# A change to a kernel

A Trainium2 kernel in raw Bass. Each change is traced through the code before it is run; then its result is given, and at the end why.

## The inputs

The reference program's inputs, by name, type and shape:

~~~text
x: float32 [4, 1024, 256]
ctx_1024: float32 [4, 77, 256]
_lenS2: int32 [4]
L0_attn_ln_w: float32 [256]
L0_attn_ln_b: float32 [256]
L0_attn_Wq: float32 [256, 256]
L0_attn_Wk: float32 [256, 256]
L0_attn_Wv: float32 [256, 512]
L0_attn_conv_q: float32 [256, 4]
L0_attn_conv_k: float32 [256, 4]
L0_attn_conv_v: float32 [512, 4]
L0_attn_Wb: float32 [256, 4]
L0_attn_Wa: float32 [256, 4]
L0_attn_A_log: float32 [4]
L0_attn_dt_bias: float32 [4]
L0_attn_Wg: float32 [256, 512]
L0_attn_norm_w: float32 [128]
L0_attn_Wo: float32 [512, 256]
L0_xattn_Wq: float32 [256, 1024]
L0_xattn_Wk: float32 [256, 1024]
L0_xattn_Wv: float32 [256, 1024]
L0_xattn_Wo: float32 [1024, 256]
L0_xattn_q_norm_w: float32 [64]
L0_xattn_k_norm_w: float32 [64]
L0_ffn_router_w: float32 [8, 256]
L0_ffn_gate_w: float32 [8, 256, 512]
L0_ffn_gate_b: float32 [8, 512]
L0_ffn_up_w: float32 [8, 256, 512]
L0_ffn_up_b: float32 [8, 512]
L0_ffn_down_w: float32 [8, 512, 256]
L0_ffn_down_b: float32 [8, 256]
~~~

## The kernel

This version passes the check below. Parts that the changes do not touch are left out, as marked.

~~~python
from contextlib import ExitStack, contextmanager
import numpy as np
import concourse.bass as bass
from concourse import mybir
P = 128
F32 = mybir.dt.float32
I32 = mybir.dt.int32
ALU = mybir.AluOpType
ACT = mybir.ActivationFunctionType
AX_X = mybir.AxisListType.X
BATCH, SEQ, D = 4, 1024, 256
KD = D // P
TILES = BATCH * SEQ // P
BLK = 4
# ... lines 15 to 19 left out
CHUNKS = SEQ // P
# ... lines 21 to 25 left out
XH, XD, CTX = 16, 64, 77
# ... lines 27 to 32 left out
HEAD_BLOCKS = BLOCKS - 3
HEAD = (HEAD_BLOCKS * BLK * P * 2 - NE * (P - 1)) // P
REGION = TILES + 1
SPARE = (NE * (P - 1) + NE * REGION + P - 1) // P
C_ID, C_LE, C_GT, C_GE, C_ONE = 0, P, 2 * P, 3 * P, 4 * P
# ... lines 38 to 59 left out
        at = C_LEV + n * HP // 2
# ... lines 61 to 77 left out
    def sem(name):
        taken.append(nc.alloc_semaphore(name=name))
        return taken[-1]
# ... lines 81 to 83 left out
def project_stage(nc, a, s):
    with ExitStack() as ctx:
        sb = lambda n, shape: ctx.enter_context(nc.sbuf_tensor(n, shape, F32))
        bank = lambda n: ctx.enter_context(nc.psum_tensor(n, [P, 512], F32))
        sem = ctx.enter_context(stage_semaphores(nc))
# ... lines 89 to 567 left out
def first_keys(sp, s):
    rows, steps, keys, landed = s["first"]
    for b in range(BATCH):
        load_keys(sp, s, b * CHUNKS, keys[:, b], landed[b])
def first_gates(queue, s, batches):
    rows, steps, keys, landed = s["first"]
    for b in batches:
        load_gates(queue, s, b * CHUNKS, rows[:, b], steps[:, b * H:(b + 1) * H], landed[b])
def load_keys(sp, s, tile, keys, landed):
    sp.dma_start(keys[:], s["qkvg"][tile, :, 0:2 * DK]).then_inc(landed, 16)
def load_gates(queue, s, tile, rows, step, landed):
    for k in range(2):
        queue.dma_start(rows[HP * k:HP * k + HP], s["cum"].rearrange("(n t r) j -> n r t j", t=2, r=2)[tile, k].unsqueeze(0)
                     .broadcast_to([HP, 2, P])).then_inc(landed, 16)
    queue.dma_start(step[:], s["step"].rearrange("(n k) j -> n k j", k=H)[tile].unsqueeze(0).broadcast_to([P, H, P])
                 ).then_inc(landed, 16)
def delta_stage(nc, a, s):
    with ExitStack() as ctx:
        sb = lambda n, shape: ctx.enter_context(nc.sbuf_tensor(n, shape, F32))
        sem = ctx.enter_context(stage_semaphores(nc))
        G, R, HALF = range(BATCH), range(2), range(2)
        per = lambda n, shape: [sb(f"{n}{b}", shape) for b in G]
# ... lines 590 to 604 left out
        PK, U, T = [of_batch(t) for t in PK_all], of_batch(U_all), of_batch(T_all)
# ... lines 606 to 613 left out
        even = sb("even", [P, 4 * ROW])
# ... lines 615 to 621 left out
        xr = per("xr", [P, D])
        w = per("w", [P, H, P])
        u = per("u", [P, H, P])
        S = per("S", [P, 2, HV])
# ... lines 626 to 630 left out
        x1t = per("x1t", [P, D])
# ... lines 632 to 637 left out
        cxT = U_all[:].rearrange("p u j -> p (u j)")[:, 0:KD * BATCH * CTX].rearrange("p (k b j) -> p k b j", k=KD, b=BATCH)
        k_sq = T_all[:].rearrange("p u j -> p (u j)")
        k_sb = [PK_all[b // 2][:].rearrange("p u j -> p (u j)")[:, b % 2 * XW:(b % 2 + 1) * XW] for b in G]
        v_some = qkT_all[:].rearrange("p u j -> p (u j)")
        v_rest = sb("vT3", [P, 2 * BATCH * CTX])
        vT = [(v_some[:, j * BATCH * CTX:(j + 1) * BATCH * CTX] if j < XJ - 2 else
               v_rest[:, (j - XJ + 2) * BATCH * CTX:(j - XJ + 3) * BATCH * CTX]) for j in range(XJ)]
        vw = [even[:, k * 2 * ROW:(k + 1) * 2 * ROW].rearrange("p (h d) -> p h d", d=D) for k in R]
# ... lines 646 to 649 left out
        ctx_len = ctx.enter_context(nc.sbuf_tensor("ctx_len", [P, BATCH], I32))
        len_f = sb("len_f", [P, BATCH])
        valid = sb("valid", [P, BATCH])
        madd = sb("madd3", [P, BATCH, CTX])
        blank = sb("blank3", [P, NE * REGION, ENT])
        M = [ctx.enter_context(nc.psum_tensor(f"psM{b}", [P, 512], F32)) for b in G]
        AB = [ctx.enter_context(nc.psum_tensor(f"psAB{k}", [P, 1024], F32)) for k in R]
        A = [AB[k][:, 0:512] for k in R]
        B = [AB[k][:, 512:1024] for k in R]
# ... lines 659 to 665 stand in the diff
                 "qq_half qq_done pq_done z_done z_sb y_done y_sb x_done x_sb uf_sb "
                 "z6_done z6_sb y6_done u12_sb ks_done w_done u_done u_sb o_done s_done sq_done rs_sd rs_done "
                 "og_done ogT_done ogT_sb wo_done x_sum st_done mv_done sd_done r_done sh_done x1_done").split()
        (set_up, base_step, base_done, diag_done, qkg_done, ke_done, E_done, qkT_done, qkT_sb, kk_half, kk_done, pk_done,
         qq_half, qq_done, pq_done, z_done, z_sb, y_done, y_sb, x_done, x_sb, uf_sb,
         z6_done, z6_sb, y6_done, u12_sb, ks_done, w_done, u_done, u_sb, o_done, s_done, sq_done, rs_sd, rs_done,
# ... lines 672 to 684 stand in the diff
        half = lambda k: slice(HP * k, HP * k + HP)
        at = lambda c, b: c * BATCH + b + 1
        LEVS, SLOTS = (4, 5), 16
        FIRST, SECOND = (0, 1), (2, 3)
        lat = lambda c, lev, b: (c * len(LEVS) + lev - LEVS[0]) * BATCH + b + 1
        Z_AT = {3: (4, FIRST), 4: (4, SECOND), 8: (5, G)}
        Y_AT = {6: (4, G), 9: (5, G)}
        X_AT = {7: (4, G), 10: (5, FIRST), 11: (5, SECOND)}
# ... lines 693 to 706 left out
        whole = at(CHUNKS - 1, BATCH - 1)
        def run(new, ready, tail, after=None, rest=None, context=None):
# ... lines 709 to 726 left out
        def _(sp):
            sp.dma_start(w_o[:], a["L0_attn_Wo"].rearrange("(h p) n -> p h n", p=P)).then_inc(weights_in, 16)
            sp.dma_start(norm_w[:], a["L0_attn_norm_w"].rearrange("(p a) -> p a", a=1)).then_inc(weights_in, 16)
            def load_values(b, c):
                sp.dma_start(vb[b][:], s["qkvg"][c + b * CHUNKS, :, 2 * DK:QKV]).then_inc(v_in[b], 16)
            def load_output_terms(b, c):
                sp.dma_start(gt[b][:], s["qkvg"][c + b * CHUNKS, :, QKV:QKV + DV]).then_inc(gx_in[b], 16)
                sp.dma_start(xr[b][:], a["x"].rearrange("b (c p) d -> b c p d", p=P)[b, c]).then_inc(gx_in[b], 16)
# ... lines 735 to 738 left out
            def diagonals_out(c, par):
                sp.wait_ge(pk_done, at(c, BATCH - 1))
# ... lines 741 to 758 left out
            def inverses_in(c, k):
                last, out, t, back = ((y6_done, u_out, U_all, u_in), (z6_done, t_out, T_all, t_in))[k]
                if c:
                    sp.wait_ge(last, at(c - 1, BATCH - 1))
# ... lines 763 to 803 left out
            def context(k):
                if k == 3 - SLOTS:
                    for b in G:
                        sp.wait_ge(qkg_done, at(CHUNKS - 1, b))
                        sp.wait_ge(ke_done, at(CHUNKS - 1, b))
# ... lines 809 to 813 left out
                    sp.dma_start(ctx_len[:], a["_lenS2"].rearrange("(a b) -> a b", a=1).broadcast_to([P, BATCH])
                                 ).then_inc(cw_in, 16)
                    for k, n in enumerate((a["L0_xattn_q_norm_w"], a["L0_xattn_k_norm_w"])):
                        for r in R:
# ... lines 818 to 821 left out
                if k == 2:
                    sp.wait_ge(madd_done, 1)
                    sp.dma_start(s["madd"].rearrange("b p c -> p b c"), madd[:]).then_inc(madd_out, 16)
                    sp.wait_ge(blank_set, NE + 3)
                    sp.dma_start(s["list"].rearrange("(p n) c -> p n c", p=P), blank[:]).then_inc(blank_out, 16)
                if k in TURNED_AT:
                    b = TURNED_AT[k]
                    sp.wait_ge(kT_sb, 2 * b + 2)
                    sp.dma_start(s["kT"][b], kT[b % 2]).then_inc(kT_out[b % 2], 16)
                if k in VW_OUT_AT:
                    b = VW_OUT_AT[k]
                    sp.wait_ge(vw_low, PAIRS * (b + 1))
# ... lines 834 to 844 stand in the diff
                pool.wait_ge(qk_in[b], c * 64 + 64)
                if c:
                    pool.wait_ge(pq_done, at(c, b) - BATCH)
                nc.gpsimd.tensor_tensor(
                    E[b][:].rearrange("p (r u) j -> p r u j", r=2),
                    gates(c, b)[:, G_BETA:G_BETA + H].rearrange("p (u r) -> p r u", r=2).unsqueeze(3).broadcast_to(
                        [P, 2, 2, P]),
                    ident.unsqueeze(1).unsqueeze(1).broadcast_to([P, 2, 2, P]), ALU.mult).then_inc(diag_done, 1)
# ... lines 853 to 867 left out
            def store(c, b):
                pool.wait_ge(x1_done, at(c, b))
                pool.dma_start(s["x1"][c + b * CHUNKS], x1t[b][:]).then_inc(x1_out[b], 16)
            def new(f, c, par):
                if f == 0 and c:
                    for b in G:
                        diagonal(c, b)
                if c == 0 and f == 3:
                    for b in G:
                        decayed(0, b, 0)
                    for b in G:
                        key_ends(0, b, 0)
                    nc.gpsimd.memset(eps[:], EPS).then_inc(set_up, 1)
                    for b in G:
                        nc.gpsimd.memset(S[b][:], 0.0).then_inc(set_up, 1)
                        for k in R:
                            nc.gpsimd.memset(UF[k][b][:], 0.0).then_inc(set_up, 1)
                if c and f % 4 == 3:
                    key_ends(c, f // 4, par)
                    decayed(c, f // 4, par)
            def tail(f, c, par, b):
                if f == 11:
                    store(c, b)
            for b in G:
                diagonal(0, b)
            for t in (U_all, T_all):
                nc.gpsimd.memset(t[:], 0.0).then_inc(zero_set, 1)
            def context(k):
                if k == 0:
                    nc.gpsimd.memset(blank[:], 0.0).then_inc(blank_set, 1)
                    pool.wait_ge(blank_set, 1)
                    for e in range(NE):
                        nc.gpsimd.tensor_scalar(blank[:, e * REGION:(e + 1) * REGION, 1],
                                                con[:, C_COL:C_COL + 1].broadcast_to([P, REGION]), float(NE),
                                                float(TILES * P + e * REGION), ALU.mult, ALU.add).then_inc(blank_set, 1)
                    nc.gpsimd.tensor_scalar(blank[:, :, 2], con[:, C_COL:C_COL + 1].broadcast_to([P, NE * REGION]), 0.0,
                                            None, ALU.add).then_inc(blank_set, 1)
                    pool.wait_ge(blank_set, NE + 2)
                    spare = blank[:, :, 1].rearrange("p (e n) -> p e n", e=NE)
                    nc.gpsimd.tensor_tensor(spare, spare, con[:, C_IOTA:C_IOTA + REGION].unsqueeze(1).broadcast_to(
                        [P, NE, REGION]), ALU.add).then_inc(blank_set, 1)
                if k in (8, 9):
# ... lines 910 to 917 stand in the diff
                def round_of(pair, k):
                    for t in range(2):
                        for b, r in ((pair[0], k), (pair[1], 1 - k)):
                            rows = half(r)
                            mm = pe.matmul(M[b][:, (2 * r + t) * P:(2 * r + t + 1) * P], qkT[b][rows, 2 + t, :],
                                           qkT[b][rows, 2 * w + t, :], start=True, stop=True)
# ... lines 924 to 930 left out
            def new(f, c, par):
                if f in (1, 2):
                    for b in (FIRST, SECOND)[f - 1]:
# ... lines 934 to 937 left out
                        for k in range(4):
                            mm = pe.transpose(M[b][:, k * P:(k + 1) * P], qk[b][:, k * P:(k + 1) * P], ident)
# ... lines 940 to 1009 left out
            def state_keys(c, par, b):
                q = b % 2
                if c == 0 and b == 0:
                    pe.wait_ge(weights_in, 32)
                    pe.wait_ge(set_up, 1 + 3 * BATCH)
# ... lines 1015 to 1081 left out
            def values(j):
                if j >= 2:
                    pe.wait_ge(vT_sb, j - 1)
# ... lines 1085 to 1088 left out
            def keys_turned(b):
                pe.wait_ge(k_scaled, b + 1)
                pe.wait_ge(*((kT_sb, 2 * b) if b else (k_out, 2 * BATCH)))
# ... lines 1092 to 1094 left out
                mm.then_inc(kT_done, 1)
            def values_out(t):
                b, m = divmod(t, PAIRS)
                if t == 0:
                    pe.wait_ge(vT_sb, XJ)
                elif t == PAIRS:
                    pe.wait_ge(kT_sb, 2 * BATCH)
                else:
                    pe.wait_ge(vw_low, t if t < PAIRS else t - 1)
                    pe.wait_ge(vw_high, t if t < PAIRS else t - 1)
# ... lines 1105 to 1110 left out
                mm.then_inc(vw_done, 1)
# ... lines 1112 to 1135 left out
        def _(act):
# ... lines 1137 to 1143 left out
            def ready(f, c, par):
                if f in X_AT:
                    lev, some = X_AT[f]
                    for b in some:
# ... lines 1148 to 1150 left out
                        else:
                            if c == 0 and b == 0:
                                act.wait_ge(weights_in, 32)
                                act.wait_ge(set_up, 1 + 3 * BATCH)
# ... lines 1155 to 1182 left out
            def deviations(c, b):
                act.wait_ge(mv_done, at(c, b))
                nc.scalar.activation(rstd[b][:], mv[b][:, 1:2], ACT.Sqrt, bias=eps[:, 0:1]).then_inc(sd_done, 1)
            def normed(c, b):
                act.wait_ge(sh_done, at(c, b))
                nc.scalar.activation(x1t[b][:], x1t[b][:], ACT.Identity, bias=shift[b][:, 0:1],
                                     scale=rstd[b][:, 0:1]).then_inc(x1_done, 1)
            def tail(f, c, par, b):
                if f == 1:
                    updates_out(c, b)
                if f == 2:
                    squares(c, b)
                if f == 6:
                    gated_out(c, b)
# ... lines 1197 to 1200 left out
            def context(k):
                if k == 0:
                    act.wait_ge(nw_done, 1)
                    for h in R:
# ... lines 1205 to 1208 left out
                if k in KEYS_AT:
                    b = KEYS_AT[k]
                    act.wait_ge(k_done, b + 1)
                    for h in R:
# ... lines 1213 to 1223 left out
                if k in TURNED_AT:
                    b = TURNED_AT[k]
                    act.wait_ge(kT_done, b + 1)
                    act.wait_ge(kT_set, 2)
                    if b >= 2:
                        act.wait_ge(kT_out[b % 2], 16)
                    for h in R:
                        for r in R:
                            rows = slice(r * XD, (r + 1) * XD)
# ... lines 1233 to 1235 left out
                        y.then_inc(kT_sb, 1)
                for t in VW_AT.get(k, ()):
                    b, m = divmod(t, PAIRS)
                    act.wait_ge(vw_done, t + 1)
                    if b >= 2 and m == 0:
                        act.wait_ge(vw_out[b % 2], 16)
                    nc.scalar.activation(vw[b % 2][0:CTX, 4 * m:4 * m + 3:2, :],
                                         vw_banks(t)[0][0:CTX, :].rearrange("p (k d) -> p k d", d=D), ACT.Copy
                                         ).then_inc(vw_low, 1)
            run(new, ready, tail, context=context)
        @block.vector
        def _(dve):
# ... lines 1248 to 1252 left out
            steps = [0]
            def link(ins):
                steps[0] += 1
                ins.then_inc(base_step, 1)
                dve.wait_ge(base_step, steps[0])
# ... lines 1258 to 1365 left out
            def residual(c, b):
                dve.wait_ge(wo_done, at(c, b))
                dve.wait_ge(gx_in[b], c * 32 + 32)
                if c:
                    dve.wait_ge(x1_out[b], c * 16)
# ... lines 1371 to 1373 left out
                nc.vector.bn_stats(stats[b][:], x1t[b][:]).then_inc(st_done, 1)
# ... lines 1375 to 1394 left out
            def context(k):
                if k == -2:
                    dve.wait_ge(cw_in, 16 * 6)
                    nc.vector.tensor_tensor(nw[:, 0:1], nw[:, 0:1], nw[:, 1:2], ALU.mult).then_inc(nw_done, 1)
                    nc.vector.tensor_scalar(len_f[:], ctx_len[:], 1.0, None, ALU.mult).then_inc(len_done, 1)
                    dve.wait_ge(len_done, 1)
                    nc.vector.tensor_tensor(valid[:], con[:, C_COL:C_COL + 1].broadcast_to([P, BATCH]), len_f[:], ALU.is_lt
                                            ).then_inc(valid_done, 1)
                    for b in G:
                        nc.vector.tensor_scalar(madd[:, b], con[:, C_IOTA:C_IOTA + CTX], len_f[:, b:b + 1], None, ALU.is_lt
                                                ).then_inc(m_half, 1)
                    dve.wait_ge(m_half, BATCH)
                    nc.vector.tensor_scalar(madd[:], madd[:], -1.0, 1e30, ALU.add, ALU.mult).then_inc(madd_done, 1)
                    dve.wait_ge(valid_done, 1)
                for j in VT_AT.get(k, ()):
                    dve.wait_ge(vT_done, j + 1)
                    nc.vector.tensor_copy(vT[j], M[2 + j % 2][:, 0:BATCH * CTX]).then_inc(vT_sb, 1)
# ... lines 1412 to 1416 left out
                if k in SCALED_AT:
# ... lines 1418 to 1425 left out
                    nc.vector.tensor_tensor(v, v, ss[b][0:CTX, :].unsqueeze(2).broadcast_to([CTX, XH, XD]), ALU.mult
                                            ).then_inc(k_scaled, 1)
                for t in VW_AT.get(k, ()):
                    b, m = divmod(t, PAIRS)
                    dve.wait_ge(vw_done, t + 1)
                    if b >= 2 and m == 0:
                        dve.wait_ge(vw_out[b % 2], 16)
                    nc.vector.tensor_copy(vw[b % 2][0:CTX, 4 * m + 1:4 * m + 4:2, :],
                                          vw_banks(t)[1][0:CTX, :].rearrange("p (k d) -> p k d", d=D)).then_inc(vw_high, 1)
            run(new, ready, tail, after, rest, context)
def cross_stage(nc, a, s):
    with ExitStack() as ctx:
        sb = lambda n, shape: ctx.enter_context(nc.sbuf_tensor(n, shape, F32))
        bank = lambda n: ctx.enter_context(nc.psum_tensor(n, [P, 512], F32))
        sem = ctx.enter_context(stage_semaphores(nc))
        T, R = range(BLK), range(2)
# ... lines 1442 to 1446 left out
        two = lambda n, shape: [sb(f"{n}{k}", shape) for k in R]
        x1_v = s["x1"].rearrange("(n t) p d -> n p t d", t=BLK)
# ... lines 1449 to 1451 left out
        late, last = s["late"][:], s["last"][:]
        QN, XN, WN, VN = XJ * BT, KD * BT, KD * XW, KCH * D
        w_q = last[:, QN:QN + WN].rearrange("p (c n) -> p c n", c=KD)
        w_r = sb("w_r", [P, KD, NE])
# ... lines 1456 to 1462 stand in the diff
        x1T = late[:, 2 * QN:2 * QN + XN].rearrange("p (c t) -> p c t", c=KD)
        qT = [r[:, 0:QN].rearrange("p (j t) -> p j t", j=XJ) for r in (late, last)]
        q2 = late[:, QN:2 * QN].rearrange("p (j t) -> p j t", j=XJ)
        ss = sb("ss4", [P, BT])
        rq = sb("rq", [P, BLK, XH])
        sc = two("sc", [P, KEYS])
        mx = two("mx", [P, XH])
        den = two("den", [P, XH])
        aT = two("aT", [P, KCH, P])
        x2t = sb("x2t", [P, BLK, D])
# ... lines 1473 to 1490 left out
        of = sb("of4", [P, FT, NE])
# ... lines 1492 to 1496 left out
        shift = sb("shift4", [P, BLK])
        S = [bank(f"xS{k}") for k in range(3)]
        TB = [bank(f"xT{k}") for k in R]
        Q, X, O = bank("xQ"), bank("xX"), bank("xO")
# ... lines 1501 to 1514 stand in the diff
        x = Experts(s, sem, x2_out, list_out, listed, at_done, row_bytes, row_idx,
                    xs=[cut(of_kT, 0, D), cut(of_kT, D, D), cut(of_kT, 2 * D, D), cut(of_aT[1], 0, D)],
                    xsT=[cut(of_kT, 3 * D, D), cut(of_aT[1], D, D)],
                    g=[cut(sc[0], q * FF, FF) for q in R], u=[cut(sc[1], q * FF, FF) for q in R],
                    hT=[cut(of_aT[0], q * FK * P, FK * P) for q in R], o=[cut(of_vw, q * D, D) for q in range(4)],
                    pG=S[0:2], pU=[S[2], TB[0]], pX=TB[1], pH=Q, pD=O)
        block = ctx.enter_context(nc.Block())
        ident = con[:, C_ID:C_ID + P]
# ... lines 1523 to 1525 left out
        SET_UP = 4 + 3 * BLK + NE + 1
        JOBS = {0: (3, 4, 5), 1: (6, 7), 2: (0,), 3: (1, 2)}
        TILE_N = BLOCKS * BLK
        def rows(c):
# ... lines 1530 to 1536 stand in the diff
                sp.dma_start(kT[k][:], s["kT"][b]).then_inc(kv_in, 16)
                sp.dma_start(madd[k][:], s["madd"][b]).then_inc(kv_in, 16)
# ... lines 1539 to 1550 stand in the diff
                sp.dma_start(y_v[n], x2t[:]).then_inc(x2_out, 16)
# ... lines 1552 to 1561 stand in the diff
                    load_kv(n // 2 + 1)
                if n:
                    store_x2(n - 1)
                if 1 <= n <= 4:
                    load_experts_early(sp, a, s, (2 * n - 2, 2 * n - 1))
# ... lines 1567 to 1575 left out
            sp.wait_ge(x2_out, 32 * BLOCKS)
        @block.gpsimd
        def _(pool):
            nc.gpsimd.memset(powers[:], -0.5).then_inc(set_up, 1)
            nc.gpsimd.memset(eps[:, 1:2], XD * EPS).then_inc(set_up, 1)
            nc.gpsimd.memset(ent[:], 0.0).then_inc(set_up, 1)
            nc.gpsimd.memset(ids[:], 0.0).then_inc(set_up, 1)
            pool.wait_ge(set_up, 4)
            for t in T:
                for k in R:
                    nc.gpsimd.tensor_scalar(ids[:, t, k, 1:2], con[:, C_COL:C_COL + 1],
                                            float(t * P), None, ALU.add).then_inc(set_up, 1)
                nc.gpsimd.tensor_scalar(ids[:, t, :, 2], con[:, C_COL:C_COL + 1].broadcast_to([P, 2]), float(t * P), None,
                                        ALU.add).then_inc(set_up, 1)
            for e in range(NE):
                nc.gpsimd.memset(cum[:, BLK, e:e + 1], float(e * REGION * P)).then_inc(set_up, 1)
# ... lines 1592 to 1597 stand in the diff
                            out=s["list"], out_offset=bass.IndirectOffsetOnAxis(ap=idx[:, k, t:t + 1], axis=0),
                            in_=ent[:, t, k, :], in_offset=None).then_inc(list_out, 16)
            def add_mask(g):
                b = g // BLK // 2
                v = heads(sc[g % 2][:])
                pool.wait_ge(kv_in, 64 * b + 64)
# ... lines 1604 to 1633 left out
                if 9 <= j < 9 + BLK:
                    listed_rows(BLOCKS - 1, (j - 9,))
            expert_gpsimd(nc, pool, x, s, between)
            pool.wait_ge(list_out, 16 * BLOCKS * BLK * 2)
# ... lines 1638 to 1650 stand in the diff
                    pe.wait_ge(x1T_sb, m * KD + KD)
                if m or j:
                    pe.wait_ge(q_sb, m * XJ + j)
                for c in range(KD):
                    mm = pe.matmul(Q[:], w_q[:, c, j * P:(j + 1) * P], x1T[:, c, :], start=c == 0, stop=c == KD - 1)
                mm.then_inc(q_done, 1)
            def square_sums(m):
                pe.wait_ge(q2_done, m * XJ + XJ)
                if m >= 2:
                    pe.wait_ge(x2T_sb, (m - 1) * 2)
                for j in range(XJ):
                    k, at = j // 4, 32 * (j % 4)
                    mm = pe.matmul(X[at:at + 32, :], con[:, C_HEAD + 32 * k:C_HEAD + 32 * k + 32], q2[:, j, :],
                                   start=k == 0, stop=k == 1, tile_position=(0, at))
                mm.then_inc(ss_done, 1)
            def sums_turned(m):
                pe.wait_ge(ss_sb, m + 1)
                for t in T:
                    mm = pe.transpose(X[:, t * P:(t + 1) * P], ss[:, t * P:(t + 1) * P], ident)
                mm.then_inc(ssT_done, 1)
            def scores(g, rider=None):
                n, t = g // BLK, g % BLK
                b = n // 2
                if t == 0:
                    pe.wait_ge(q_sb, n * XJ + XJ)
                    pe.wait_ge(kv_in, b * 64 + 64)
# ... lines 1677 to 1705 left out
            def x2_turned(n, k):
                if k == 0:
                    pe.wait_ge(x2_done, n + 1)
                    if n == BLOCKS - 1:
                        pe.wait_ge(counted, n)
# ... lines 1711 to 1717 left out
            def logits(n, to):
                pe.wait_ge(x2T_sb, n * 2 + 2)
                if n == 0:
                    pe.wait_ge(wr_in, 16 * KD)
# ... lines 1722 to 1726 left out
            def counts(n, to):
                pe.wait_ge(picked, n + 1)
# ... lines 1729 to 1732 left out
            pe.wait_ge(wq_in, 16)
# ... lines 1734 to 1743 left out
            for n in range(BLOCKS):
                for t in T:
# ... lines 1746 to 1780 left out
                    if t == 2 and n == BLOCKS - 1:
                        logits(n - 1, X).then_inc(lg_done, 1)
            pe.wait_ge(lg_sb, BLOCKS - 1)
            counts(BLOCKS - 2, X).then_inc(cn_done, 1)
            def between(j):
                if j in (1, 2):
                    x2_turned(BLOCKS - 1, j - 1)
                if j == 3:
                    logits(BLOCKS - 1, X).then_inc(lg_done, 1)
                if j == 6:
                    pe.wait_ge(lg_sb, BLOCKS)
                    counts(BLOCKS - 1, X).then_inc(cn_done, 1)
            expert_tensor(nc, pe, x, s, between)
        @block.scalar
        def _(act):
            def x1_out(m):
                act.wait_ge(x1T_done, m + 1)
                for c in range(KD):
                    nc.scalar.activation(x1T[:, c, :], (Q, X)[c][:], ACT.Copy).then_inc(x1T_sb, 1)
            def query_out(m, j):
                act.wait_ge(q_done, m * XJ + j + 1)
                nc.scalar.activation(qT[m % 2][:, j, :], Q[:], ACT.Copy).then_inc(q_sb, 1)
                if m:
                    act.wait_ge(ss_done, m)
                act.wait_ge(q_sb, m * XJ + j + 1)
                nc.scalar.activation(q2[:, j, :], qT[m % 2][:, j, :], ACT.Square).then_inc(q2_done, 1)
            def sums_out(m):
# ... lines 1808 to 1810 left out
                nc.scalar.activation(ss[:], X[:], ACT.Sqrt, bias=eps[:, 1:2]).then_inc(ss_sb, 1)
# ... lines 1812 to 1838 left out
            def weights_exp(m):
                act.wait_ge(shifted, m + 1)
                nc.scalar.activation(pr[:], pr[:], ACT.Exp).then_inc(exped, 1)
            act.wait_ge(set_up, 2)
# ... lines 1843 to 1893 left out
        def _(dve):
            V, done = nc.vector, [0]
            def link(ins):
                done[0] += 1
                ins.then_inc(steps, 1)
                dve.wait_ge(steps, done[0])
# ... lines 1900 to 1903 left out
            def shifted_logits(m):
                dve.wait_ge(lg_sb, m + 1)
                link(V.tensor_reduce(row[:], lg[:], AX_X, ALU.max))
                V.tensor_tensor(pr[:], lg[:], ex(row[:]), ALU.subtract).then_inc(shifted, 1)
            def top_two(m):
                dve.wait_ge(exped, m + 1)
# ... lines 1910 to 1920 left out
                V.tensor_scalar(pick[:], pick[:], 1.5, None, ALU.is_lt).then_inc(picked, 1)
                dve.wait_ge(picked, m + 1)
# ... lines 1923 to 1927 left out
            def counts_out(m, frm):
                V.tensor_copy(cnt[:].rearrange("p k t e -> p (k t e)"), frm[:, 0:2 * BLK * NE]).then_inc(counted, 1)
            def entries(m):
                dve.wait_ge(counted, m + 1)
                if m == 0:
                    dve.wait_ge(set_up, SET_UP)
# ... lines 1934 to 1941 left out
                if m:
                    dve.wait_ge(list_out, 16 * m * BLK * 2)
# ... lines 1944 to 1949 left out
                V.tensor_scalar(ent[:, :, :, 1:3], ids[:, :, :, 1:3], float(m * BT), None, ALU.add).then_inc(placed, 1)
                dve.wait_ge(placed, m + 1)
# ... lines 1952 to 1967 left out
            def head_list(part):
# ... lines 1969 to 1976 left out
                if part == 2:
                    tiles_placed(HEAD, full)
                    V.tensor_copy(s["tile_r"][:, 0:HEAD], skip[:, 0:HEAD]).then_inc(listed, 1)
                    V.tensor_copy(s["tile_e"][:, 0:HEAD], off[:, 0:HEAD]).then_inc(listed, 1)
                    dve.wait_ge(listed, 2)
            def rest_list():
# ... lines 1983 to 1990 left out
                V.tensor_copy(s["tile_r"][:, HEAD:FT], skip[:, 0:n]).then_inc(listed, 1)
                V.tensor_copy(s["tile_e"][:, HEAD:FT], off[:, 0:n]).then_inc(listed, 1)
# ... lines 1993 to 2121 left out
def load_experts_late(eng, a, s):
# ... lines 2123 to 2125 left out
    eng.dma_start(s["b_d"], a["L0_ffn_down_b"].unsqueeze(0).broadcast_to([P, NE, D])).then_inc(s["late_in"], 16)
# ... lines 2127 to 2130 left out
class Experts:
    def __init__(self, s, sem, x2_out, list_out, listed, at_done, rows, idx, xs, xsT, g, u, hT, o, pG, pU, pX, pH, pD):
        self.rows, self.idx, self.xs, self.g, self.u, self.o = rows, idx, xs, g, u, o
# ... lines 2134 to 2136 left out
        self.x2_out, self.list_out, self.listed, self.at_done = x2_out, list_out, listed, at_done
# ... lines 2138 to 2147 left out
def expert_sync(nc, sp, x, s, between):
    lists = s["list"].rearrange("(n p) c -> n p c", p=P)
    sp.wait_ge(x.listed, 2)
    sp.wait_ge(x.list_out, 16 * HEAD_BLOCKS * BLK * 2)
    for j in range(FT):
        q = j % 8
        if j == HEAD:
            sp.wait_ge(x.listed, 4)
            sp.wait_ge(x.list_out, 16 * BLOCKS * BLK * 2)
# ... lines 2157 to 2159 left out
        sp.dma_start(x.rows[q][:], lists[bass.ds(r, 1)].rearrange("n p c -> (n p) c")).then_inc(x.rows_in[q], 16)
        between(j)
def expert_gpsimd(nc, pool, x, s, between):
    def gather(j):
        q = j % 4
        if j == 0:
            pool.wait_ge(x.x2_out, 32 * HEAD_BLOCKS)
        if j == 3:
            pool.wait_ge(x.at_done, BLOCKS * BLK)
        if j == HEAD:
            pool.wait_ge(x.x2_out, 32 * BLOCKS)
# ... lines 2171 to 2173 left out
        seen = HEAD_BLOCKS * BLK if j < HEAD else TILES
# ... lines 2175 to 2177 left out
    def scatter(j):
        q = j % 4
        if j == 0:
            pool.wait_ge(x.x2_out, 32 * BLOCKS)
# ... lines 2182 to 2201 left out
def expert_tensor(nc, pe, x, s, between):
    ident = s["con"][:, C_ID:C_ID + P]
    w_gu, w_d = s["w_gu"], s["w_d"]
    pe.wait_ge(s["early_in"], EARLY_LOADS * 16)
    pe.wait_ge(x.listed, 2)
# ... lines 2207 to 2219 left out
        for k, to in enumerate((x.pG[q], x.pU[q])):
# ... lines 2221 to 2244 left out
    for j in range(FT + 2):
        if j == HEAD:
            pe.wait_ge(x.listed, 4)
# ... lines 2248 to 2281 left out
def expert_vector(nc, dve, x, s, last_residual, between):
    b_gu, b_d = s["b_gu"], s["b_d"]
    def indices(j):
# ... lines 2285 to 2288 left out
        nc.vector.tensor_copy(x.idx[q][:], x.rows[q][:, 1:3]).then_inc(x.idx_done, 1)
    def biased(j, e):
# ... lines 2291 to 2293 left out
        for k, (to, frm, done) in enumerate(((x.g[q], x.pG[q], x.gb_done), (x.u[q], x.pU[q], x.ub_done))):
            dve.wait_ge(x.gu_done, 2 * j + k + 1)
            nc.vector.tensor_tensor(to, frm[:], b_gu[:, bass.ds(e, 1), k * FF:(k + 1) * FF], ALU.add).then_inc(done, 1)
# ... lines 2297 to 2301 left out
    def out(j, e):
# ... lines 2303 to 2306 left out
        nc.vector.tensor_tensor(x.o[r], x.pD[:, 0:D], b_d[:, bass.ds(e, 1), :], ALU.add).then_inc(x.ob_done, 1)
        dve.wait_ge(x.ob_done, j + 1)
        nc.vector.tensor_scalar(x.o[r], x.o[r], x.rows[j % 8][:, 0:1], None, ALU.mult).then_inc(x.o_done, 1)
# ... lines 2310 to 2315 left out
    for j in range(FT + 2):
        if j == HEAD:
            dve.wait_ge(x.listed, 4)
# ... lines 2319 to 2328 left out
def final_stage(nc, a, s, out):
    with ExitStack() as ctx:
        sb = lambda n, shape, dt=F32: ctx.enter_context(nc.sbuf_tensor(n, shape, dt))
        sem = ctx.enter_context(stage_semaphores(nc))
        N, T = range(BLOCKS), range(BLK)
# ... lines 2334 to 2341 left out
        set_up, st_done, mv_done, sd_done, r_done, sh_done, z_done, z_out = [
            sem(f"f_{n}") for n in "set_up st_done mv_done sd_done r_done sh_done z_done z_out".split()]
# ... lines 2344 to 2352 left out
        def _(pool):
            nc.gpsimd.memset(eps[:], EPS).then_inc(set_up, 1)
        @block.scalar
        def _(act):
            act.wait_ge(set_up, 1)
# ... lines 2358 to 2390 left out
def build(nc, a, out):
    dram = lambda n, shape: nc.dram_tensor(n, shape, F32, kind="Internal").ap()
    s = {
# ... lines 2394 to 2397 left out
        "image": dram("image", [2, P, BATCH * H, HP]),
        "x1": dram("x1", [TILES, P, D]),
        "kT": dram("kT", [BATCH, P, XW // P, 2, KC]),
        "vw": dram("vw", [BATCH, XH * CTX, D]),
        "madd": dram("madd", [BATCH, P, CTX]),
        "x2": dram("x2", [TILES, P, D]),
        "y": dram("y", [TILES + SPARE, P, D]),
        "list": dram("list", [NE * REGION * P, ENT]),
    }
    with ExitStack() as kept, stage_semaphores(nc) as sem:
        sb = lambda n, shape, dt=F32: kept.enter_context(nc.sbuf_tensor(n, shape, dt))
# ... lines 2409 to 2414 stand in the diff
            s["carried"] = one("carried", [P, BLK * QKV])
            s["carried_out"] = sem("carried_out")
            s["first"] = (one("grows", [P, BATCH, 2, P]),
                          one("steps", [P, BATCH * H, P]), one("qks", [P, BATCH, 2 * DK]),
                          [sem(f"qk_in{b}") for b in range(BATCH)])
            project_stage(nc, a, s)
            delta_stage(nc, a, s)
        with ExitStack() as experts:
            ex = lambda n, shape, dt=F32: experts.enter_context(nc.sbuf_tensor(n, shape, dt))
            s["w_gu"] = ex("w_gu", [P, NE, KD, 2 * FF])
            s["late"] = ex("late", [P, NE * FK * D + NE * D])
            s["w_d"] = s["late"][:, 0:NE * FK * D].rearrange("p (e k d) -> p e k d", e=NE, k=FK)
            s["b_d"] = s["late"][:, NE * FK * D:NE * FK * D + NE * D].rearrange("p (e d) -> p e d", e=NE)
            s["last"] = ex("last", [P, XW // P * BT + KD * XW + (XH * CTX + P - 1) // P * D])
# ... lines 2429 to 2451 left out
~~~

## The check

Each version is built for the chip and then run in the instruction-level simulator with its race detector on. The run must end, and the outputs must be finite and agree with the reference within bounds. A version can fail by a data race, a semaphore race, a deadlock, NaN or inf, wrong values, a read of memory that it has not written, or a refusal by the build. The simulator fills memory that was never written with NaN and refuses most reads of bytes that still belong to an earlier tile.

## Change 1, to the kernel above

~~~diff
--- before.py
+++ after.py
@@ -659,7 +659,7 @@
         weights_in = sem("weights_in2")
         v_in = [sem(f"v_in{b}") for b in G]
         gx_in = [sem(f"gx_in{b}") for b in G]
-        x1_out = [sem(f"x1_out{b}") for b in G]
+        x1_out = s["x1_out"]
         zero_set, lane_out, n_in, img_set, u_out, t_out, u_in, t_in = [
             sem(f"d_{n}") for n in "zero_set lane_out n_in img_set u_out t_out u_in t_in".split()]
         names = ("set_up base_step base_done diag_done qkg_done ke_done E_done qkT_done qkT_sb kk_half kk_done pk_done "
@@ -672,13 +672,12 @@
          og_done, ogT_done, ogT_sb, wo_done, x_sum, st_done, mv_done, sd_done, r_done, sh_done, x1_done) = [
             sem(f"d_{n}") for n in names]
         (cx_in, cw_in, wv_in, nw_done, cxT_done, cxT_sb, k_done, vT_done, k_out, ksq_done, ss_done, ksd_done, kr_done, rm_done,
-         len_done, valid_done, m_half, madd_done, k_scaled, kT_set, kT_done, kT_sb, vT_sb, vw_done, vw_low, vw_high,
-         madd_out, blank_out, blank_set) = [
+         len_done, valid_done, m_half, madd_done, k_scaled, kT_set, kT_done, kT_sb, vT_sb, vw_done, vw_low, vw_high, blank_set) = [
             sem(f"c_{n}") for n in
             ("cx_in cw_in wv_in nw_done cxT_done cxT_sb k_done vT_done k_out ksq_done ss_done ksd_done kr_done rm_done "
              "len_done valid_done m_half madd_done k_scaled kT_set kT_done kT_sb vT_sb vw_done vw_low vw_high "
-             "madd_out blank_out blank_set").split()]
-        kT_out, vw_out = [sem(f"c_kT_out{k}") for k in R], [sem(f"c_vw_out{k}") for k in R]
+             "blank_set").split()]
+        kT_out, vw_out, madd_out, blank_out = s["kv_out"]
         block = ctx.enter_context(nc.Block())
         head = lambda slot: 2 * (slot % 2) + slot // 2
         ident = con[:, C_ID:C_ID + P]
@@ -834,11 +833,8 @@
                     sp.wait_ge(vw_high, PAIRS * (b + 1))
                     sp.dma_start(s["vw"][b].rearrange("(h k) d -> k h d", k=CTX), vw[b % 2][0:CTX]).then_inc(vw_out[b % 2], 16)
             run(new, lambda f, c, par: None, tail, context=context)
-            sp.wait_ge(madd_out, 16)
-            sp.wait_ge(blank_out, 16)
-            for k in R:
-                sp.wait_ge(kT_out[k], 32)
-                sp.wait_ge(vw_out[k], 32)
+            sp.wait_ge(x1_out[0], 16 * BLK)
+            sp.dma_start(s["xr"][:], s["x1"][0:BLK].rearrange("t p d -> p t d")).then_inc(s["xr_in"], 16)
         @block.gpsimd
         def _(pool):
             def diagonal(c, b):
@@ -910,8 +906,6 @@
                     pool.wait_ge(*((k_done, BATCH) if k == 8 else (vT_done, XJ)))
                     nc.gpsimd.memset(kT[k - 8], 0.0).then_inc(kT_set, 1)
             run(new, lambda f, c, par: None, tail, context=context)
-            for b in G:
-                pool.wait_ge(x1_out[b], 16 * CHUNKS)
         @block.tensor
         def _(pe):
             def products(c, w, free, crossed, done):
@@ -1456,7 +1450,7 @@
         eps = sb("eps4", [P, 2])
         powers = sb("powers4", [P, BLK])
         xq = late[:, 2 * QN + XN:2 * QN + XN + BLK * D].rearrange("p (t d) -> p t d", t=BLK)
-        xr = sb("xr4", [P, BLK, D])
+        xr = s["xr"]
         kT = two("kT4_", [P, XJ, 2, KC])
         vw = [last[:, QN + WN:QN + WN + VN].rearrange("p (c d) -> p c d", d=D), sb("vw4_1", [P, KCH, D])]
         madd = two("madd4_", [P, CTX])
@@ -1501,14 +1495,16 @@
         full, ahead, behind = sb("full4", [P, NE]), sb("ahead4", [P, NE]), sb("behind4", [P, NE])
         row_bytes = [sb(f"rows6_{q}", [P, ENT]) for q in range(8)]
         row_idx = [ctx.enter_context(nc.sbuf_tensor(f"idx6_{q}", [P, 2], I32)) for q in range(8)]
-        names = ("steps shifted exped picked counted placed list_out seen listed wq_in wr_in set_up xq_in xr_in kv_in x2_out x1T_done x1T_sb q_done q_sb q2_done "
+        names = ("steps shifted exped picked counted placed list_out seen listed wq_in wr_in set_up xq_in kv_in x2_out x1T_done x1T_sb q_done q_sb q2_done "
                  "ss_done ss_sb ssT_done rq_half rq_done sc_done sc_taken masked mx_done sub_done exp_done sum_done "
                  "den_done scaled tr_done tr_taken at_done y_done st_done mv_done var_up r_done sh_done x2_done "
                  "x2T_done x2T_sb lg_done lg_sb cn_done").split()
-        (steps, shifted, exped, picked, counted, placed, list_out, seen, listed, wq_in, wr_in, set_up, xq_in, xr_in, kv_in, x2_out, x1T_done, x1T_sb, q_done, q_sb, q2_done,
+        (steps, shifted, exped, picked, counted, placed, list_out, seen, listed, wq_in, wr_in, set_up, xq_in, kv_in, x2_out, x1T_done, x1T_sb, q_done, q_sb, q2_done,
          ss_done, ss_sb, ssT_done, rq_half, rq_done, sc_done, sc_taken, masked, mx_done, sub_done, exp_done, sum_done,
          den_done, scaled, tr_done, tr_taken, at_done, y_done, st_done, mv_done, var_up, r_done, sh_done, x2_done,
          x2T_done, x2T_sb, lg_done, lg_sb, cn_done) = [sem(f"x_{n}") for n in names]
+        xr_in, x1_out = s["xr_in"], s["x1_out"]
+        kT_out, vw_out, madd_out, blank_out = s["kv_out"]
         flat = lambda t, n: t[:].rearrange(n)
         of_kT, of_aT, of_vw = flat(kT[0], "p j r c -> p (j r c)"), [flat(t, "p c j -> p (c j)") for t in aT], flat(vw[1], "p c d -> p (c d)")
         cut = lambda t, lo, n: t[:, lo:lo + n]
@@ -1530,7 +1526,6 @@
             return min(P, KEYS - c * P)
         @block.sync
         def _(sp):
-            sp.dma_start(xq, x1_v[0]).then_inc(xq_in, 16)
             sp.dma_start(w_q, a["L0_xattn_Wq"].rearrange("(k p) n -> p k n", p=P)).then_inc(wq_in, 16)
             def load_kv(b):
                 k = b % 2
@@ -1539,12 +1534,18 @@
                 sp.dma_start(vw[k][:, 0:KCH - 1, :], s["vw"][b, 0:(KCH - 1) * P].rearrange("(c p) d -> p c d", p=P)
                              ).then_inc(kv_in, 16)
                 sp.dma_start(vw[k][0:rows(KCH - 1), KCH - 1, :], s["vw"][b, (KCH - 1) * P:KEYS]).then_inc(kv_in, 16)
+            def load_x1(n, to, landed):
+                sp.wait_ge(x1_out[n // 2], 16 * CHUNKS)
+                sp.dma_start(to, x1_v[n]).then_inc(landed, 16)
+            sp.wait_ge(madd_out, 16)
+            for k in R:
+                sp.wait_ge(kT_out[k], 32)
+                sp.wait_ge(vw_out[k], 32)
             load_kv(0)
+            load_x1(1, xq, xq_in)
             for c in range(KD):
                 sp.dma_start(w_r[:, c, :], a["L0_ffn_router_w"].rearrange("e (k p) -> p k e", p=P)[:, c, :],
                              allow_slow_non_contiguous=True).then_inc(wr_in, 16)
-            sp.wait_ge(x1T_done, 1)
-            sp.dma_start(xq, x1_v[1]).then_inc(xq_in, 16)
             def store_x2(n):
                 sp.wait_ge(x2_done, n + 1)
                 sp.dma_start(x2_v[n], x2t[:]).then_inc(x2_out, 16)
@@ -1552,10 +1553,10 @@
             for n in range(BLOCKS):
                 if n:
                     sp.wait_ge(y_done, n * 2)
-                sp.dma_start(xr[:], x1_v[n]).then_inc(xr_in, 16)
+                    load_x1(n, xr[:], xr_in)
                 if n + 2 < BLOCKS:
                     sp.wait_ge(x1T_done, n + 2)
-                    sp.dma_start(xq, x1_v[n + 2]).then_inc(xq_in, 16)
+                    load_x1(n + 2, xq, xq_in)
                 if n % 2 == 0 and n // 2 + 1 < BATCH:
                     if n:
                         sp.wait_ge(at_done, n * BLK)
@@ -1592,6 +1593,8 @@
             nc.gpsimd.tensor_scalar(k128[:], con[:, C_IOTA:C_IOTA + TILES], float(P), None, ALU.mult).then_inc(set_up, 1)
             def listed_rows(m, tiles):
                 pool.wait_ge(placed, m + 1)
+                if m == 0:
+                    pool.wait_ge(blank_out, 16)
                 for t in tiles:
                     for k in R:
                         nc.gpsimd.indirect_dma_start(
@@ -1638,13 +1641,14 @@
         @block.tensor
         def _(pe):
             def x1_turned(m):
-                pe.wait_ge(xq_in, m * 16 + 16)
+                rows = xq if m else xr
+                pe.wait_ge(xq_in if m else xr_in, m * 16 if m else 16)
                 if m:
                     pe.wait_ge(q_sb, m * XJ)
                     pe.wait_ge(rq_done, m)
                 for c in range(KD):
                     for t in T:
-                        mm = pe.transpose((Q, X)[c][:, t * P:(t + 1) * P], xq[:, t, c * P:(c + 1) * P], ident)
+                        mm = pe.transpose((Q, X)[c][:, t * P:(t + 1) * P], rows[:, t, c * P:(c + 1) * P], ident)
                 mm.then_inc(x1T_done, 1)
             def queries(m, j):
                 if j == 0:
@@ -2409,6 +2413,10 @@
         s["con"] = sb("con", [P, C_N])
         s["tile_e"] = sb("tile_e", [P, FT], I32)
         s["tile_r"] = sb("tile_r", [P, FT], I32)
+        two = lambda n: [sem(f"{n}{k}") for k in range(2)]
+        s["x1_out"] = [sem(f"x1_out{b}") for b in range(BATCH)]
+        s["kv_out"] = (two("c_kT_out"), two("c_vw_out"), sem("c_madd_out"), sem("c_blank_out"))
+        s["xr"], s["xr_in"] = sb("xr4", [P, BLK, D]), sem("xr_in")
         with ExitStack() as first:
             one = lambda n, shape: first.enter_context(nc.sbuf_tensor(n, shape, F32))
             s["gates"] = one("gates", [P, TILES, GATES])
~~~

### Trace

1. The hunks, in order.
 - Delta names: `x1_out` becomes `s["x1_out"]`. `madd_out`, `blank_out`, `kT_out`, `vw_out` come from `s["kv_out"]`.
 - Delta sync tail: the waits on `madd_out`, `blank_out`, `kT_out`, `vw_out` go. A wait `x1_out[0] >= 16 * BLK` and a DMA of `x1[0:BLK]` into `s["xr"]` come in.
 - Delta gpsimd tail: the four waits `x1_out[b] >= 16 * CHUNKS` go.
 - Cross names: `xr` and `xr_in` come from `s`, as do the shared semaphores.
 - Cross sync: the first `xq` load goes, `load_x1` comes in, and the K/V waits are placed before `load_kv(0)`. Loads of `xq` now start at block 1, and `xr` loads in the loop at n=1.
 - Cross gpsimd: `listed_rows(0)` waits `blank_out >= 16`.
 - Cross tensor: `x1_turned(0)` reads `xr`, later trips read `xq`.
 - `build`: the semaphores and the 4 KiB `xr4` are made in the outer scope.

2. Names and tuples. `two("c_kT_out")`, `two("c_vw_out")`, `sem("c_madd_out")`, `sem("c_blank_out")` unpack in the order used in both stages. The delta tuple drops two names and so does its string. The cross tuple drops `xr_in` and so does its string. `rows` inside `x1_turned` is local, so it does not disturb the function `rows(c)`. This closes.

3. The early `xr` load. Could `x1_out[0] >= 64` be met by parts of different stores? `residual(c, b)` waits `x1_out[b] >= c * 16` before it rewrites `x1t[b]`, and `store(c, b)` waits `x1_done`, which follows. Store 4 of batch 0 is therefore issued only after 64 has been reached. The count 64 means that stores 0 to 3 landed. The bytes read are `x1` tiles 0 to 3, which are block 0 of `"(n t) p d -> n p t d"`. The later stores of batch 0 go to tiles 4 to 7. The load is right and ordered.

4. `xr_in` and `xq_in` counts. `xr` load 0 gives 16, and the loop's n=1 load gives 32, so block n still has n*16+16. `xq` loads are blocks 1, 2, ..., so block m has landed at m*16, which is the new wait. m=0 waits `xr_in >= 16`; m=1 waits `xq_in >= 16`; m=7 waits 112. Are two `xq` loads ever in flight together? Load 2 waits `x1T_done >= 2`, after trip 1 consumed load 1. In general load n+2 waits n+2. The last, n=5, loads block 7. This closes.

5. Reuse of `xr` while PE reads it. The n=1 load waits `y_done >= 2`. Block 0's scores need `q_sb`, which needs `x1T_sb` and therefore the transposes of block 0. The output of block 0 follows these, so the new PE reader is finished. The vector engine's own reader lies in left-out lines, under the same `y_done` wait.

6. DRAM reads in the cross stage. `load_x1(n)` waits `x1_out[n // 2] >= 128`. Blocks 0 and 1 are batch 0, and block 7 is batch 3. Stores per batch: c = 0..7, eight times 16 = 128. K/V: batches 0 and 2 use `kT_out[0]`, 1 and 3 use `kT_out[1]`, so 32 each. The `act.wait_ge(kT_out[b % 2], 16)` and both `vw_out` waits separate the two DMAs on each semaphore. `madd` waits 16. `blank_out` guards the scatter into `list`. Every DRAM read or overwrite in view is ordered.

7. SBUF sources of those stores. Removed waits: `x1_out[b] >= 128` for all four b, and `madd_out`, `blank_out`, `kT_out`, `vw_out`. They ordered DRAM and also kept `x1t`, `madd3`, `blank3`, the `kT` tiles and `even` alive until the DMA had read them. The tensors behind these are entered in `delta_stage`'s `ExitStack` or in `build`'s `first`, so their bytes are handed out again when it exits. Is there a remaining wait inside the stage for the last store of each? For `x1t[b]` the largest in-stage `wait_ge` is `x1_out[b] >= c * 16` with c=7, which is 112; no `wait_ge` names the eighth store's count. For `vw[b % 2]` and `kT[b % 2]` the in-stage wait is 16, so the DMA of b=2 or 3 has none. Sync finishing its block only issues the `vw` and `kT` DMAs; the Trainium skill on DMA says that what an author has is the completion semaphore.

8. What does the cross stage write before those completions? On sync the first instruction is now `sp.dma_start(w_q, ...)`, ahead of the new waits on `kT_out` and `vw_out`. On gpsimd the first instructions are memsets of `powers`, `eps`, `ent`, `ids`, with no wait. ACT writes `x1T`, `qT[0]` and `q2` into `late` once `xr_in` and the PE allow, and `xr_in` hangs on only the fourth store of batch 0. None stands behind a cross-stage `wait_ge` on `x1_out[1..3] >= 128`, and no `wait_ge` on a store stands before the gpsimd memsets there.

9. Do the addresses meet? The sizes that can be inferred are: `w_gu` about 64 KiB, `late` 40 KiB, `last` 34 KiB, all stacked from the point where `first` began. The `w_q` part starts 16 KiB into `last`, so about 120 to 128 KiB from that base. In delta, the `first` tiles take about 38 KiB, followed by, among others, `PK_all`, `U_all`, `T_all`, `qkT_all` and `even`. `vw` takes 16*256 floats from each half of `even`, so `even` is 32 KiB. A rough stack puts `even` near 114 to 146 KiB, if allocation is a stack in code order. `x1t`, `madd3` and `blank3` stand later, around 170 to 195 KiB. Cross's small pool tiles after `x2t` come near 184 KiB. Both pairs, `w_q` against `even` and `ent`/`ids`/`cum` against `x1t` or its neighbours, plausibly share bytes. Lines 590 to 630 and 1473 to 1490 are left out, so exact addresses cannot be settled.

10. Does queue order rescue `w_q` over `even`? Both DMAs are issued from sync. The Trainium skill says data descriptors of two DMAs on one engine are not ordered in completion, and across the 16 engines nothing orders them. No completion wait lies between the last `vw` store and the `w_q` load. For gpsimd, a store of `x1t[3]` is issued, the block ends and the memsets follow; the issue of a DMA alone does not say that its read is over, and what the end of the block adds is not settled here.

11. Space. `xr4` is 4*256*4 = 4096 bytes per partition, and is now held in the project and delta stages too. The delta total cannot be formed because of left-out lines; the reuse of `U_all` and `PK_all` for context work shows it is tight, so a refusal stays possible.

12. Deadlock. `load_x1` waits only on stores issued earlier by gpsimd. `listed_rows(0)` waits on a DMA issued long before. No cycle appears.

13. Weighing. Counts, shapes and DRAM order hold. The weak place is SBUF reuse: the removed drains protected the sources of the last stores, and the new waits stand only before DRAM reads and the scatter into `list`, after `w_q` and the pool memsets. If any of those early writes shares bytes with a source tile whose store is not shown complete, the detector can report a data race. Refusal for space is the second risk. A data race is the forecast, held open by the unseen addresses.

Verdict before the run: it fails with a data race (chance of passing: 37 in 100).

### Result

The version failed with a data race.

~~~text
RaceCondition: Single-core race (core 0)
WRITE(last) without proper synchronization with prior op READ(even) that updates c_vw_out1 to 32, but this WRITE only waited on c_vw_out1 >= 16. Both are SDMA packets (numbered per (queue, engine) ring, over the whole run, in the order their producers registered them): prior is packets on HWDGE queue of SP (qSPDynamicHW) engines 0,1,2,3,4,5,6,7,8,9,10 (#496 on engine 0); current is packets on HWDGE queue of SP (qSPDynamicHW) engines 0,1,2,3,4,5,6,7,8,9,10,11,12,13,14,15 (#498 on engine 0): the two DMAs spray these bytes over their engines differently (or the simulator does not know which engin [cut]
Prior Instruction I-2973 :  SP DMACopy wait:S[c_vw_high]>=16 out=[dt.float32@vw_set+946176:[[256, 77], [19712, 16], [1, 256]]] in=[dt.float32@even_set+4096:[[8192, 77], [256, 16], [1, 256]]] queue=qSPDynamicHW mode=Copy oob_is_err=True cce_op=AluOpType.bypass single_packet=False ant_dge_precooked=True  update:S[c_vw_out1]+=16
Current Instruction I-10184 :  SP DMACopy out=[dt.float32@last_set+4096:[[8704, 128], [1024, 2], [1, 1024]]] in=[dt.float32@in_L0_xattn_Wq_set:[[1024, 128], [131072, 2], [1, 1024]]] queue=qSPDynamicHW mode=Copy oob_is_err=True cce_op=AluOpType.bypass single_packet=False ant_dge_precooked=True  update:S[x_wq_in]+=16
~~~

## Why change 1 failed

Another version passed the same check. Against the failing version (the hunks that bear on the fault; 10 others are left out):

~~~diff
--- before.py
+++ after.py
@@ -672,12 +673,13 @@
          og_done, ogT_done, ogT_sb, wo_done, x_sum, st_done, mv_done, sd_done, r_done, sh_done, x1_done) = [
             sem(f"d_{n}") for n in names]
         (cx_in, cw_in, wv_in, nw_done, cxT_done, cxT_sb, k_done, vT_done, k_out, ksq_done, ss_done, ksd_done, kr_done, rm_done,
-         len_done, valid_done, m_half, madd_done, k_scaled, kT_set, kT_done, kT_sb, vT_sb, vw_done, vw_low, vw_high, blank_set) = [
+         len_done, valid_done, m_half, madd_done, k_scaled, kT_set, kT_done, kT_sb, vT_sb, vw_done, vw_low, vw_high,
+         madd_out, blank_out, blank_set) = [
             sem(f"c_{n}") for n in
             ("cx_in cw_in wv_in nw_done cxT_done cxT_sb k_done vT_done k_out ksq_done ss_done ksd_done kr_done rm_done "
              "len_done valid_done m_half madd_done k_scaled kT_set kT_done kT_sb vT_sb vw_done vw_low vw_high "
-             "blank_set").split()]
-        kT_out, vw_out, madd_out, blank_out = s["kv_out"]
+             "madd_out blank_out blank_set").split()]
+        kT_out, vw_out = [sem(f"c_kT_out{k}") for k in R], [sem(f"c_vw_out{k}") for k in R]
         block = ctx.enter_context(nc.Block())
         head = lambda slot: 2 * (slot % 2) + slot // 2
         ident = con[:, C_ID:C_ID + P]
@@ -835,6 +837,12 @@
             run(new, lambda f, c, par: None, tail, context=context)
             sp.wait_ge(x1_out[0], 16 * BLK)
             sp.dma_start(s["xr"][:], s["x1"][0:BLK].rearrange("t p d -> p t d")).then_inc(s["xr_in"], 16)
+            sp.wait_ge(x1_last, 16 * BATCH)
+            sp.wait_ge(madd_out, 16)
+            sp.wait_ge(blank_out, 16)
+            for k in R:
+                sp.wait_ge(kT_out[k], 32)
+                sp.wait_ge(vw_out[k], 32)
         @block.gpsimd
         def _(pool):
             def diagonal(c, b):
@@ -1534,18 +1545,11 @@
                 sp.dma_start(vw[k][:, 0:KCH - 1, :], s["vw"][b, 0:(KCH - 1) * P].rearrange("(c p) d -> p c d", p=P)
                              ).then_inc(kv_in, 16)
                 sp.dma_start(vw[k][0:rows(KCH - 1), KCH - 1, :], s["vw"][b, (KCH - 1) * P:KEYS]).then_inc(kv_in, 16)
-            def load_x1(n, to, landed):
-                sp.wait_ge(x1_out[n // 2], 16 * CHUNKS)
-                sp.dma_start(to, x1_v[n]).then_inc(landed, 16)
-            sp.wait_ge(madd_out, 16)
-            for k in R:
-                sp.wait_ge(kT_out[k], 32)
-                sp.wait_ge(vw_out[k], 32)
             load_kv(0)
-            load_x1(1, xq, xq_in)
             for c in range(KD):
                 sp.dma_start(w_r[:, c, :], a["L0_ffn_router_w"].rearrange("e (k p) -> p k e", p=P)[:, c, :],
                              allow_slow_non_contiguous=True).then_inc(wr_in, 16)
+            sp.dma_start(xq, x1_v[1]).then_inc(xq_in, 16)
             def store_x2(n):
                 sp.wait_ge(x2_done, n + 1)
                 sp.dma_start(x2_v[n], x2t[:]).then_inc(x2_out, 16)
~~~

Nothing waited for the last `vw` store to finish reading `even` before `w_q` was loaded over it. The out offset 946176 is 3*16*77*256, so I-2973 stores batch 3. It reads `vw[1]`, which starts 4096 elements into `even`, and takes `c_vw_out1` to 32. I-10184 is the `w_q` load into `last` at element 4096. By the message these bytes overlap.

Before batch 3's values are written, `act` and `dve` wait `vw_out[b % 2]` at 16. SP waits on their counts before issuing the store, so it likely inherits the 16 that the message credits; 32 is never waited for before `w_q`. The change moved `sp.wait_ge(vw_out[k], 32)` from the end of the delta stage to just before `load_kv(0)`, after `w_q`. That protects the DRAM reader, not the SBUF source whose bytes are reused. In the passing kernel the wait on SP before the stage ended protected the same `w_q` load.

The repair makes the semaphores local again and puts these waits back at the end of delta's sync block. That cures the reported pair. The deciding rule is on the skill's DMA page: within one engine's queue an earlier descriptor has finished reading when a later one completes, but nothing orders DMAs across the 16 engines. The message puts the store on engines 0 to 10 and the load on engines 0 to 15, so the shared queue does not order the two, and no wait on a completion semaphore covers the store here. A chip could therefore store `w_q` values into `vw` (not run).

The trace in hindsight. Steps 7, 8 and 10 decided it: the DMAs bringing `vw_out` to 32 had no wait before the stage's bytes were reused, and `w_q` came first.

Step 10 is false in "No completion wait lies between": `x1_out[0] >= 64` does, though it does not cover that store. Its remark on two DMAs on one engine does not fit this pair either: the earlier DMA reads the bytes, and the page guarantees that read within one engine's queue; what leaves the pair unordered is the different spread over engines. Step 9's addresses were a guess over left-out lines. Its 114 and 120 to 128 KiB would put `w_q` in the first half of `even`; the message names the second half, while confirming 32 KiB for `even`, 34 KiB for `last` and the 16 KiB offset.

The result settles that `w_q` meets `even` and that step 11's space fits. The pool memset doubt is not named by the message; the passing version waits `x1_last` and `x1_out` inside the delta stage.

To carry over. When a drain wait at the end of a stage is moved to the DRAM reader in the next stage, check also the SBUF source of the drained store: any earlier write into its reused bytes, other than a DMA on the same queue that moves each shared byte on the same engine, needs the store shown complete first, as that full completion count does.
